# A change to a kernel

A Trainium2 kernel in Tile for eight cores. Each change is traced through the code before it is run; then its result is given, and at the end why.

## The inputs

From the reference program:

~~~python
kernel_name = 'mk_xattn_ffn_d1_seqx_r4_c97a85'
~~~

The reference program's inputs, by name, type and shape, before any split over the cores:

~~~text
x: bfloat16 [8, 512, 256]
ctx_1024: bfloat16 [8, 512, 256]
L0_xattn_w_igate: bfloat16 [4, 768]
L0_xattn_b_igate: bfloat16 [4]
L0_xattn_w_fgate: bfloat16 [4, 768]
L0_xattn_b_fgate: bfloat16 [4]
L0_xattn_ln_weight: bfloat16 [256]
L0_ffn_w_gate: bfloat16 [768, 256]
L0_ffn_w_up: bfloat16 [768, 256]
L0_ffn_w_down: bfloat16 [256, 768]
~~~

## The kernel

This version passes the check below.

~~~python
import math
import ml_dtypes
import numpy as np
import concourse.bass as bass
from concourse import mybir
from concourse.libnrt import CoreAddress
from concourse.replica_groups import get_dma_mask_from_physical, logical_to_physical_core_id
ALL = ("core_a", "core_b", "hbm")
GROUPS = [list(range(8))]
NEG = -1.0e30
SLOT = [1, 2, 3, 5, 6, 7]
def input_shard_spec():
    return {
        "x": (ALL, None, None),
        "ctx_1024": (ALL, None, None),
        "L0_ffn_w_down": (ALL, None),
    }
def _consts():
    eye = np.eye(128, dtype=np.float32)
    tri = np.triu(np.ones((128, 128), np.float32))
    mean = np.zeros((128, 2, 4), np.float32)
    for k in range(2):
        for e in range(2):
            mean[e * 64:e * 64 + 64, k, 2 * k + e] = 1.0 / 64
    cb = np.concatenate([eye, np.where(tri > 0, 0.0, NEG), tri, np.ones((128, 128)), mean.reshape(128, 8)], axis=1)
    rows = np.zeros((2, 4, 1796), np.float32)
    for h in range(4):
        rows[:, h, h * 128:(h + 1) * 128] = 1.0
        rows[:, h, 512 + h * 128:512 + (h + 1) * 128] = -1.0
        o = 1024 + (h // 2) * 128 + (h % 2) * 64
        rows[:, h, o:o + 64] = 1.0
        rows[:, h, 256 + o:256 + o + 64] = -1.0
        rows[:, h, 1664 + h] = 1.0
    rows[:, :, 1536:1664] = -1.0
    rows[:, :, 1668:1796] = 1.0
    neg = np.zeros((8, 1), np.float32)
    neg[4:] = -1.0
    return (eye, cb.astype(ml_dtypes.bfloat16), rows.reshape(8, 1796).astype(ml_dtypes.bfloat16), neg)
def kernel(tc, ins, outs):
    nc = tc.nc
    dt = mybir.dt
    f32, bf, i16, u16 = dt.float32, dt.bfloat16, dt.int16, dt.uint16
    OP, AF, AX = mybir.AluOpType, mybir.ActivationFunctionType, mybir.AxisListType
    V, S, G, T = nc.vector, nc.scalar, nc.gpsimd, nc.tensor
    x, ctx = ins["x"], ins["ctx_1024"]
    out = outs[0]
    cf_np, cb_np, c8_np, ng_np = _consts()
    cf_d = nc.inline_tensor(cf_np, name="const_f32")
    cb_d = nc.inline_tensor(cb_np, name="const_bf16")
    c8_d = nc.inline_tensor(c8_np, name="const_rows")
    ng_d = nc.inline_tensor(ng_np, name="const_neg")
    pid = nc.sync.partition_id()
    with tc.sbuf_pool(name="sb", bufs=1) as sb, tc.psum_pool(name="ps", bufs=1) as ps, \
            tc.sbuf_pool(name="wk", bufs=2) as wk:
        def tile(shape, dtype, name, pool=sb, **kw):
            return pool.tile(shape, dtype, name=name, **kw)
        def psA(shape, dtype=f32, name="psa"):
            return ps.tile(shape, dtype, name=name, tag="A", bufs=1)
        def psB(shape, dtype=f32, name="psb"):
            return ps.tile(shape, dtype, name=name, tag="B", bufs=2)
        def psC(shape, dtype=f32, name="psc"):
            return ps.tile(shape, dtype, name=name, tag="C", bufs=1)
        def psY(shape, dtype=f32, name="psy"):
            return ps.tile(shape, dtype, name=name, tag="Y", bufs=2)
        def psH(shape, dtype=f32, name="psh"):
            return ps.tile(shape, dtype, name=name, tag="H", bufs=2)
        xb = tile([128, 4, 256], bf, "xb")
        cx = tile([128, 4, 256], bf, "cx")
        cfs = tile([128, 128], f32, "cfs")
        cbs = tile([128, cb_np.shape[1]], bf, "cbs")
        c8s = tile([8, c8_np.shape[1]], bf, "c8s")
        ngs = tile([8, 1], f32, "ngs")
        wif = tile([8, 768], bf, "wif")
        brow = tile([1, 8], bf, "brow")
        x_v = x[0].rearrange("(c p) d -> p c d", p=128)
        c_v = ctx[0].rearrange("(c p) d -> p c d", p=128)
        lnw = tile([128, 256], bf, "lnw")
        wgu = tile([128, 2, 256], bf, "wgu")
        wd = tile([32, 768], bf, "wd")
        row = (pid * 6 // 8) * 128
        nc.sync.dma_start(out=xb[:, 0:2], in_=x_v[:, 0:2])
        nc.scalar.dma_start(out=cx[:], in_=c_v)
        nc.gpsimd.dma_start(out=cbs[:], in_=cb_d[:])
        nc.sync.dma_start(out=xb[:, 2:4], in_=x_v[:, 2:4])
        nc.scalar.dma_start(out=wif[0:4, :], in_=ins["L0_xattn_w_igate"][:, :])
        nc.scalar.dma_start(out=wif[4:8, :], in_=ins["L0_xattn_w_fgate"][:, :])
        S.preload_act_table_set("natural_log_exp_and_others")
        nc.sync.dma_start(out=wgu[:, 0, :], in_=ins["L0_ffn_w_gate"][bass.ds(row, 128), :])
        nc.sync.dma_start(out=wgu[:, 1, :], in_=ins["L0_ffn_w_up"][bass.ds(row, 128), :])
        nc.sync.dma_start(out=wd[:], in_=ins["L0_ffn_w_down"][:, :])
        nc.gpsimd.dma_start(out=cfs[:], in_=cf_d[:])
        nc.sync.dma_start(out=brow[:, 0:4], in_=ins["L0_xattn_b_igate"][:].unsqueeze(0))
        nc.sync.dma_start(out=brow[:, 4:8], in_=ins["L0_xattn_b_fgate"][:].unsqueeze(0))
        nc.gpsimd.dma_start(out=c8s[:], in_=c8_d[:])
        nc.gpsimd.dma_start(out=ngs[:], in_=ng_d[:])
        nc.gpsimd.dma_start(out=lnw[:], in_=ins["L0_xattn_ln_weight"][:].unsqueeze(0).to_broadcast([128, 256]))
        idf = cfs[:]
        idb, maskb, trib, oneb = (cbs[:, i * 128:(i + 1) * 128] for i in range(4))
        mean8 = cbs[:, 512:520].rearrange("p (k h) -> p k h", k=2)
        selc = c8s[:, 0:512]
        negsel = c8s[:, 512:1024].rearrange("k (h m) -> k h m", h=4)
        selp = c8s[:, 1024:1280].rearrange("k (h m) -> k h m", h=2)
        negselp = c8s[:, 1280:1536].rearrange("k (h m) -> k h m", h=2)
        negone8 = c8s[:, 1536:1664]
        eye8 = c8s[:, 1664:1668]
        warm = tile([128, 512], bf, "warm")
        V.memset(warm[:], 0.0)
        def keep_warm(n, pool_):
            dm = pool_([128, 512], f32, "dm")
            for _ in range(n):
                T.matmul(dm[:], lhsT=warm[:, 0:128], rhs=warm[:], start=True, stop=True)
        big8 = tile([8, 128], f32, "big8")
        V.memset(big8[:], -3.0e38)
        kTz = tile([128, 4, 512], bf, "kTz")
        V.memset(kTz[64:128, 0:4:2, :], 0.0)
        V.memset(kTz[0:64, 1:4:2, :], 0.0)
        sbd = tile([128, 3, 2, 2, 129], bf, "sbd")
        G.memset(sbd[:], 0.0)
        va = tile([128, 4, 4, 129], bf, "va")
        V.memset(va[:, :, :, 128:129], 1.0)
        cc = tile([128, 4], f32, "cc")
        V.memset(cc[:, 0:1], 1e-5)
        V.memset(cc[:, 3:4], 32768.0)
        V.memset(cc[:, 1:2], math.log(8.0))
        V.memset(cc[:, 2:3], math.log(math.sqrt(64e-5) * 8e-6))
        kps = [psC([128, 512], bf, "kps0"), psY([128, 512], bf, "kps1")]
        kT = tile([128, 2, 512], bf, "kT")
        wps = psA([128, 6, 8], bf, "wps")
        wT = tile([128, 6, 8], bf, "wT")
        st = tile([128, 4, 6], f32, "st")
        mv = tile([128, 4, 2], f32, "mv")
        xc = tile([128, 4, 256], bf, "xc")
        xps = [psH([128, 512], bf, f"xps{k}") for k in range(2)]
        xT = tile([128, 2, 512], bf, "xT")
        lnv = tile([128, 4], f32, "lnv")
        rstd = tile([128, 4], f32, "rstd")
        eb = tile([128, 4], f32, "eb")
        gp = psY([128, 3, 4, 8], f32, "gp")
        z = tile([128, 4, 8], f32, "z")
        na = tile([128, 4, 4], f32, "na")
        lf = tile([128, 4, 4], f32, "lf")
        lfs = tile([128, 2, 4, 4], bf, "lfs")
        ac = tile([128, 4, 2, 4], f32, "ac")
        asp = tile([128, 4, 2, 4], bf, "asp")
        pc = tile([128, 4, 4], f32, "pc")
        m = tile([8, 512], f32, "m")
        mh = tile([8, 512], bf, "mh")
        m8 = tile([8, 512], bf, "m8")
        a8 = tile([8, 512], bf, "a8")
        en = tile([128, 4, 4], f32, "en")
        lnh = tile([128, 4], f32, "lnh")
        w1 = tile([128, 256], f32, "w1")
        vm = tile([128, 4, 4], f32, "vm")
        rm = tile([8, 3, 4], bf, "rm")
        mr = m8[:, 127:511:128]
        wl = tile([128, 6, 4], f32, "wl")
        kw = tile([128, 6, 4, 64], bf, "kw")
        rt = tile([128, 2, 384], bf, "rt")
        qs = tile([128, 2, 384], bf, "qs")
        qkb = tile([128, 4, 4, 128], bf, "qkb")
        x1 = tile([128, 4, 256], f32, "x1")
        hm = tile([128, 4], f32, "hm")
        sh = tile([128, 704], bf, "sh")
        wall = tile([128, 8, 704], bf, "wall")
        def cs_(c):
            return slice(c * 128, (c + 1) * 128)
        class Quant:
            def __init__(self, w, nb, parts, nm):
                self.nb, self.parts, self.wv = nb, parts, w.rearrange("p (b e) -> p b e", e=32)
                self.am = tile([parts, nb], f32, "am" + nm)
                self.sc = tile([parts, nb], f32, "sc" + nm)
                self.iv = tile([parts, nb], f32, "iv" + nm)
                self.qi = tile([parts, nb, 32], i16, "qi" + nm)
                self.qb = tile([parts, nb, 32], bf, "qb" + nm)
                self.dq = tile([parts, nb, 32], bf, "dq" + nm)
            def bc(self, t):
                return t[:].unsqueeze(2).to_broadcast([self.parts, self.nb, 32])
            def amax(self):
                V.tensor_reduce(self.am[:], self.wv, AX.X, OP.max, apply_absolute_value=True)
            def scale(self):
                V.tensor_scalar(self.sc[:], self.am[:], 1.0 / 7.0, 1e-12, OP.mult, OP.max)
            def recip(self):
                V.reciprocal(self.iv[:], self.sc[:])
            def quant(self):
                V.tensor_tensor(self.qi[:], self.wv, self.bc(self.iv), OP.mult)
            def clip(self):
                V.tensor_scalar(self.qb[:], self.qi[:], -8.0, 7.0, OP.max, OP.min)
            def dequant(self):
                G.tensor_tensor(self.dq[:], self.qb[:], self.bc(self.sc), OP.mult)
            def flat(self):
                return self.dq[:].rearrange("p b e -> p (b e)")
        qg = Quant(wgu[:].rearrange("p a b -> p (a b)"), 16, 128, "g")
        qd = Quant(wd[:], 24, 32, "d")
        def w_transpose():
            gps = psC([128, 4, 128], bf, "gps")
            for a in range(4):
                T.transpose(gps[:, a, :], qg.flat()[:, a * 128:(a + 1) * 128], idb)
            S.copy(sh[:, 0:512], gps[:].rearrange("p a b -> p (a b)"))
            dps = psC([128, 6, 32], bf, "dps")
            for a in range(6):
                T.transpose(dps[:, a, :], qd.flat()[:, a * 128:(a + 1) * 128], idb[0:32, 0:32])
            S.copy(sh[:, 512:704], dps[:].rearrange("p a b -> p (a b)"))
        def w_gather():
            with tc.collective(replica_groups=GROUPS, shared_outs=[wall[:]], sems=1) as col:
                inc = col.remote_dma_broadcast_einops(wall[:], sh[:], remote_sem=col.sems[0], repeat="R p c -> S p R c")
                col.wait_inc(col.sems[0], inc, acquire=[wall[:]])
        def gm_local(parts, nm):
            loc = tile([128, 1], f32, "loc" + nm)
            V.tensor_reduce(loc[:], parts, AX.X, OP.max)
            tp = psA([128, 128], f32, "tp" + nm)
            T.matmul(tp[:], lhsT=loc[:].to_broadcast([128, 128]), rhs=idf, start=True, stop=True)
            return tp
        def gm_send(tp, nm):
            l1 = tile([128, 1], f32, "l1" + nm)
            V.tensor_reduce(l1[:], tp[:], AX.X, OP.max)
            ev = tile([128, 8], f32, "ev" + nm)
            with tc.collective(replica_groups=GROUPS, shared_outs=[ev[:]], sems=1) as col:
                inc = col.remote_dma_broadcast_einops(ev[:], l1[:], remote_sem=col.sems[0], repeat="R p c -> S p (R c)")
                col.wait_inc(col.sems[0], inc, acquire=[ev[:]])
            return ev
        def gm_scale(ev, nm, floor):
            jk = tile([128, 8], f32, "jk" + nm)
            s_ = tile([128, 1], f32, "scl" + nm)
            V.tensor_scalar(jk[:], ev[:], 1.0 / 32767.0, floor, OP.mult, OP.max, accum_out=s_[:])
            i_ = tile([128, 1], f32, "inv" + nm)
            V.reciprocal(i_[:], s_[:])
            return s_, i_
        gf = tile([128, 6, 512], f32, "gf")
        uf = tile([128, 6, 512], f32, "uf")
        gm = tile([128, 6], f32, "gm")
        um = tile([128, 6], f32, "um")
        hsg = tile([128, 1], f32, "hsg")
        gq = tile([128, 6, 512], i16, "gq")
        th = tile([128, 6, 512], f32, "th")
        sq = tile([128, 6, 512], u16, "sq")
        pf = tile([128, 6, 512], f32, "pf")
        uq = tile([128, 6, 512], i16, "uq")
        uqa = tile([128, 6, 512], i16, "uqa")
        pm = tile([128, 6], f32, "pm")
        f1 = tile([128, 1], f32, "f1")
        e1 = tile([128, 1], f32, "e1")
        pq = tile([128, 6, 512], i16, "pq")
        pqa = tile([128, 6, 512], i16, "pqa")
        om = tile([128, 6], f32, "om")
        f2 = tile([128, 1], f32, "f2")
        e2 = tile([128, 1], f32, "e2")
        so = tile([128, 1], f32, "so")
        oi = gq
        oq = tile([128, 6, 512], bf, "oq")
        ob = [tile([128, 256], bf, f"ob{c}") for c in range(4)]
        every = [tile([128, 8, 256], bf, f"every{c}") for c in range(4)]
        ring = [psB, psB, psC, psY, psY, psH]
        ring2 = [psB, psB, psC, psY]
        pts = {}
        def mm(mat, ic):
            pts[mat, ic] = pt = ring[ic]([128, 512], f32, f"gu{mat}{ic}")
            for k in range(2):
                T.matmul(pt[:], lhsT=wall[:, SLOT[ic], (mat * 2 + k) * 128:(mat * 2 + k + 1) * 128], rhs=xq[:, k, :],
                         start=(k == 0), stop=(k == 1))
            S.copy((gf, uf)[mat][:, ic, :], pt[:])
        def mx(mat, ic):
            V.tensor_reduce((gm, um)[mat][:, ic:ic + 1], pts[mat, ic][:], AX.X, OP.max, apply_absolute_value=True)
        def f_gq(ic):
            if ic == 0:
                S.activation(gq[:, ic, :], gf[:, ic, :], AF.Copy, scale=igv[:])
            else:
                G.tensor_scalar(gq[:, ic, :], gf[:, ic, :], igv[:], 1.0, OP.mult, OP.mult)
        def f_th(ic):
            S.activation(th[:, ic, :], gq[:, ic, :], AF.Tanh, scale=hsg[:])
        def f_sq(ic):
            if ic == 5:
                S.activation(sq[:, ic, :], th[:, ic, :], AF.Identity, scale=32768.0, bias=cc[:, 3:4])
            else:
                (V if ic == 0 else G).tensor_scalar(sq[:, ic, :], th[:, ic, :], 32768.0, 32768.0, OP.mult, OP.add)
        def f_pf(ic):
            V.tensor_tensor(pf[:, ic, :], gq[:, ic, :], sq[:, ic, :], OP.mult)
        def f_pm(ic):
            V.tensor_reduce(pm[:, ic:ic + 1], pf[:, ic, :], AX.X, OP.max, apply_absolute_value=True)
        def f_uqa(ic):
            S.activation(uqa[:, ic, :], uf[:, ic, :], AF.Abs, scale=iuv[:])
        def f_uq(ic):
            V.tensor_scalar(uq[:, ic, :], uf[:, ic, :], iuv[:], None, OP.mult)
        ENG = {mybir.EngineType.PE, mybir.EngineType.DVE, mybir.EngineType.Activation, mybir.EngineType.Pool}
        with tc.manual_schedule(engines=ENG):
            keep_warm(7, psB)
            for k in range(2):
                for c in range(4):
                    T.transpose(kps[k][:, cs_(c)], cx[:, c, k * 128:(k + 1) * 128], idb)
                S.copy(kT[:, k, :], kps[k][:])
                for e in range(2):
                    r = slice(e * 64, e * 64 + 64)
                    G.tensor_copy(kTz[r, 2 * k + e, :], kT[r, k, :])
            def ln_c(c):
                V.tensor_scalar(xc[:, c, :], xb[:, c, :], mv[:, c, 0:1], None, OP.subtract)
                for k in range(2):
                    T.transpose(xps[k][:, cs_(c)], xc[:, c, k * 128:(k + 1) * 128], idb)
            V.bn_stats(out=st[:, 0, :], in_=xb[:, 0, :])
            V.bn_stats(out=st[:, 1, :], in_=xb[:, 1, :])
            V.bn_aggr(out=mv[:, 0, :], in_=st[:, 0, :])
            V.bn_stats(out=st[:, 2, :], in_=xb[:, 2, :])
            V.bn_aggr(out=mv[:, 1, :], in_=st[:, 1, :])
            ln_c(0)
            V.bn_stats(out=st[:, 3, :], in_=xb[:, 3, :])
            ln_c(1)
            V.bn_aggr(out=mv[:, 2, :], in_=st[:, 2, :])
            V.bn_aggr(out=mv[:, 3, :], in_=st[:, 3, :])
            ln_c(2)
            ln_c(3)
            for k in range(6):
                T.transpose(wps[:, k, :], wif[:, k * 128:(k + 1) * 128], idb[0:8, 0:8])
            S.activation(lnv[:], mv[:, :, 1], AF.Ln, bias=cc[:, 0:1])
            V.tensor_copy(xT[:, 0, :], xps[0][:])
            S.copy(xT[:, 1, :], xps[1][:])
            V.tensor_copy(wT[:], wps[:])
            qg.amax()
            S.activation(rstd[:], lnv[:], AF.Exp, scale=-0.5)
            S.activation(eb[:], lnv[:], AF.Exp, scale=0.5, bias=cc[:, 2:3])
            keep_warm(2, psB)
            for c in range(4):
                T.matmul(gp[:, 0, c, :], lhsT=oneb[0:1, :], rhs=brow[:], start=(c == 0), stop=False)
                for k in range(4):
                    T.matmul(gp[:, 0, c, :], lhsT=kT[:, k % 2, cs_(c)], rhs=wT[:, 2 + k, :], start=False, stop=False)
            for c in range(4):
                for k in range(2):
                    T.matmul(gp[:, 1, c, :], lhsT=xT[:, k, cs_(c)], rhs=wT[:, k, :], start=False, stop=False)
            for c in range(4):
                for k in range(2):
                    T.matmul(gp[:, 2, c, 0:4], lhsT=kT[:, k, cs_(c)], rhs=mean8[:, k, :], start=False,
                             stop=(c == 3 and k == 1))
            V.tensor_scalar(lnh[:], lnv[:], -0.5, None, OP.mult)
            qg.scale()
            V.tensor_tensor(z[:], gp[:, 1], rstd[:].unsqueeze(2).to_broadcast([128, 4, 8]), OP.mult)
            qg.recip()
            V.tensor_tensor(z[:], gp[:, 0], z[:], OP.add)
            V.scalar_tensor_tensor(na[:], z[:, :, 4:8], -1.0, z[:, :, 4:8], OP.mult, OP.min)
            S.activation(na[:], na[:], AF.Exp)
            S.activation(na[:], na[:], AF.Ln, bias=1.0)
            V.tensor_copy(vm[:], gp[:, 2, :, 0:4])
            qg.quant()
            V.scalar_tensor_tensor(lfs[:, 0], z[:, :, 4:8], 0.0, na[:], OP.min, OP.subtract)
            V.scalar_tensor_tensor(lf[:], z[:, :, 4:8], 0.0, na[:], OP.min, OP.subtract)
            V.tensor_tensor(lfs[:, 1], lf[:], lfs[:, 0], OP.subtract)
            def scores(c, pool_):
                qk = pool_([128, 4, 128], f32, "qk")
                for h in range(4):
                    T.matmul(qk[:, h, :], lhsT=kTz[:, h, cs_(c)], rhs=xT[:, h // 2, cs_(c)], start=(h == 0), stop=(h == 3))
                S.copy(qkb[:, c], qk[:])
            lgs = {}
            def lg_mask(c):
                lgs[c] = psB([128, 4, 128], f32, "lg")
                T.matmul(lgs[c][:], lhsT=idb, rhs=maskb.unsqueeze(1).to_broadcast([128, 4, 128]), start=True, stop=False)
            def lg_a(c):
                T.matmul(lgs[c][:].rearrange("p h s -> p (h s)"), lhsT=a8[:, cs_(c)], rhs=selc, start=False, stop=False)
            def lg_m(c):
                for h in range(4):
                    T.matmul(lgs[c][:, h, :], lhsT=negsel[:, h, :], rhs=m8[:, cs_(c)], start=False, stop=(h == 3))
            scores(0, psH)
            scores(1, psC)
            scores(2, psH)
            pp = psY([128, 4, 4], f32, "pp")
            for part in range(2):
                T.matmul(pp[:], lhsT=trib, rhs=lfs[:, part], start=(part == 0), stop=False)
                for c in range(3):
                    T.matmul(pp[:, c + 1:4, :], lhsT=oneb,
                             rhs=lfs[:, part, c:c + 1, :].to_broadcast([128, 3 - c, 4]), start=False,
                             stop=(part == 1 and c == 2))
            lg_mask(0)
            lg_mask(1)
            qg.clip()
            qd.amax()
            V.tensor_tensor(ac[:], z[:, :, 0:4].unsqueeze(2).to_broadcast([128, 4, 2, 4]),
                            pp[:].unsqueeze(2).to_broadcast([128, 4, 2, 4]), OP.subtract)
            arp = psA([8, 512], f32, "arp")
            aps = psY([8, 512], bf, "aps")
            for c in range(4):
                T.transpose(arp[:, cs_(c)], ac[:, c].rearrange("p a h -> p (a h)"), idf)
            V.tensor_copy(asp[:, :, 0, :], ac[:, :, 0, :])
            V.tensor_tensor(asp[:, :, 1, :], ac[:, :, 0, :], asp[:, :, 0, :], OP.subtract)
            for c in range(4):
                T.transpose(aps[:, cs_(c)], asp[:, c].rearrange("p a h -> p (a h)"), idb)
            qd.scale()
            qd.recip()
            def scan(c):
                V.tensor_tensor_scan(m[:, cs_(c)], arp[:, cs_(c)], big8[:], m[:, c * 128 - 1:c * 128] if c else -3.0e38,
                                     OP.max, OP.max)
                S.copy(mh[:, cs_(c)], m[:, cs_(c)])
            def split(c):
                V.scalar_tensor_tensor(m8[:, cs_(c)], mh[:, cs_(c)], ngs[:], m[:, cs_(c)], OP.mult, OP.add)
            scan(0)
            S.copy(a8[:], aps[:])
            scan(1)
            split(0)
            scan(2)
            split(1)
            scan(3)
            split(2)
            S.copy(pc[:], pp[:])
            lg_a(0)
            lg_a(1)
            lg_m(0)
            lg_m(1)
            split(3)
            mc = psY([128, 4, 4], f32, "mc")
            def values(c):
                G.tensor_tensor(va[:, c, :, 0:64], cx[:, c, :].rearrange("p (h d) -> p h d", h=4),
                                vm[:, c, :].unsqueeze(2).to_broadcast([128, 4, 64]), OP.subtract)
                G.tensor_tensor(va[:, c, :, 64:128], va[:, c, :, 0:64], w1[:].rearrange("p (h d) -> p h d", h=4), OP.mult)
            G.tensor_scalar(w1[:], lnw[:], 1.0, 1.0, OP.mult, OP.add)
            values(0)
            values(1)
            qg.dequant()
            values(2)
            values(3)
            exs, cts, ys, sns, nns, vss, m2s, hxs = ({} for _ in range(8))
            hT = []
            def st_ex(c):
                exs[c] = tile([128, 4, 128], bf, f"ex{c}")
                S.activation(exs[c][:], lgs[c][:], AF.Exp)
            def st_ct(c):
                cts[c] = tile([128, 4, 128], bf, f"ct{c}")
                V.tensor_tensor(cts[c][:], exs[c][:], qkb[:, c], OP.mult)
            def st_y(c):
                ys[c] = y = psY([128, 4, 128], f32, "y")
                sns[c] = sn = psA([128, 4], f32, "sn")
                if c:
                    for p in range(2):
                        qc = qs[:, p, (c - 1) * 128:c * 128]
                        T.matmul(y[:, 2 * p:2 * p + 2, :], lhsT=qc, rhs=sbd[:, c - 1, p, :, 0:128], start=(p == 0), stop=False)
                        T.matmul(sn[:, 2 * p:2 * p + 2], lhsT=qc, rhs=sbd[:, c - 1, p, :, 128], start=(p == 0), stop=False)
                for h in range(4):
                    T.matmul(y[:, h, :], lhsT=cts[c][:, h, :], rhs=va[:, c, h, 0:128], start=(c == 0 and h == 0), stop=(h == 3))
                    T.matmul(sn[:, h:h + 1], lhsT=cts[c][:, h, :], rhs=va[:, c, h, 128:129], start=(c == 0 and h == 0), stop=(h == 3))
            def st_n(c):
                ysq = tile([128, 4, 64], f32, "ysq", wk)
                nn = tile([128, 4], f32, "nn", wk)
                vss[c] = vs = tile([128, 4], f32, "vs", wk)
                S.activation(ysq[:], ys[c][:, :, 0:64], AF.Square)
                V.scalar_tensor_tensor(nn[:], sns[c][:], -1.0, en[:, c, :], OP.mult, OP.max)
                V.tensor_tensor(nn[:], sns[c][:], nn[:], OP.max)
                S.activation(nn[:], nn[:], AF.Square, scale=math.sqrt(64e-5), bias=eb[:, c:c + 1])
                V.tensor_reduce(vs[:], ysq[:], AX.X, OP.add)
                V.tensor_tensor(vs[:], vs[:], nn[:], OP.add)
                S.activation(vs[:], vs[:], AF.Ln, scale=1.0 / 64)
                S.activation(vs[:], vs[:], AF.Exp, scale=-0.5)
            def st_x1(c):
                if c < 3:
                    yw = tile([128, 4, 64], f32, "yw", wk)
                    V.tensor_tensor(yw[:], ys[c][:, :, 64:128], vss[c][:].unsqueeze(2).to_broadcast([128, 4, 64]), OP.mult)
                    G.tensor_tensor(x1[:, c, :], yw[:].rearrange("p h d -> p (h d)"), xb[:, c, :], OP.add)
                    return
                for h in range(4):
                    hs = slice(h * 64, (h + 1) * 64)
                    V.scalar_tensor_tensor(x1[:, c, hs], ys[c][:, h, 64:128], vss[c][:, h:h + 1], xb[:, c, hs], OP.mult, OP.add)
            def st_bn(c):
                s2 = tile([128, 6], f32, "s2", wk)
                m2 = tile([128, 2], f32, "m2", wk)
                r2 = tile([128, 1], f32, "r2", wk)
                m2s[c] = (m2, r2)
                V.bn_stats(out=s2[:], in_=x1[:, c, :])
                V.bn_aggr(out=m2[:], in_=s2[:])
                S.activation(r2[:], m2[:, 1:2], AF.Ln, bias=cc[:, 0:1])
                S.activation(r2[:], r2[:], AF.Exp, scale=-0.5)
            def st_hx(c):
                m2, r2 = m2s[c]
                hxs[c] = hx = tile([128, 256], f32, "hx", wk)
                if not hT:
                    hT.extend(psH([128, 512], f32, f"hT{k}") for k in range(2))
                if c < 3:
                    nmr = tile([128, 1], f32, "nmr", wk)
                    G.tensor_scalar(nmr[:], m2[:, 0:1], r2[:], -1.0, OP.mult, OP.mult)
                    G.tensor_scalar(hx[:], x1[:, c, :], r2[:], nmr[:], OP.mult, OP.add)
                else:
                    V.tensor_scalar(hx[:], x1[:, c, :], m2[:, 0:1], r2[:], OP.subtract, OP.mult)
            def st_hm(c):
                V.tensor_reduce(hm[:, c:c + 1], hxs[c][:], AX.X, OP.max, apply_absolute_value=True)
            def st_hT(c):
                for k in range(2):
                    T.transpose(hT[k][:, cs_(c)], hxs[c][:, k * 128:(k + 1) * 128], idf)
            def st_kw(i, engs):
                o = i * (i - 1) // 2
                for j in range(i):
                    engs[j].tensor_tensor(kw[:, o + j, :, :], cx[:, j, :].rearrange("p (h d) -> p h d", h=4),
                                          wl[:, o + j, :].unsqueeze(2).to_broadcast([128, 4, 64]), OP.mult)
            def st_state(i):
                o = i * (i - 1) // 2
                for p in range(2):
                    sp = psC([128, 2, 129], f32, "sp")
                    for j in range(i):
                        T.matmul(sp[:], lhsT=kw[:, o + j, 2 * p:2 * p + 2, :].rearrange("p h d -> p (h d)"),
                                 rhs=va[:, j, 2 * p:2 * p + 2, :], start=(j == 0), stop=(j == i - 1))
                    S.copy(sbd[0:64, i - 1, p, 0, :], sp[0:64, 0, :])
                    S.copy(sbd[64:128, i - 1, p, 1, :], sp[64:128, 1, :])
            st_ex(0)
            V.tensor_tensor(rm[:], mr.unsqueeze(2).to_broadcast([8, 3, 4]),
                            eye8.unsqueeze(1).to_broadcast([8, 3, 4]), OP.mult)
            st_ex(1)
            st_ct(0)
            for c in range(4):
                T.matmul(mc[:, c, :], lhsT=m8[:, cs_(c)], rhs=eye8, start=(c == 0), stop=(c == 3))
            rb = psA([128, 3, 4], f32, "rb")
            T.matmul(rb[:], lhsT=negone8, rhs=rm[:].rearrange("k i h -> k (i h)"), start=True, stop=True)
            for i in range(1, 4):
                o = i * (i - 1) // 2
                V.tensor_tensor(wl[:, o:o + i, :], ac[:, 0:i, 0, :], rb[:, i - 1:i, :].to_broadcast([128, i, 4]), OP.add)
            V.tensor_tensor(en[:], pc[:], mc[:], OP.add)
            V.tensor_tensor(en[:], en[:], lnh[:].unsqueeze(2).to_broadcast([128, 4, 4]), OP.add)
            S.activation(wl[:], wl[:], AF.Exp)
            S.activation(en[:], en[:], AF.Exp, scale=-1.0, bias=cc[:, 1:2])
            st_y(0)
            rps = []
            for p in range(2):
                rp = psH([128, 384], f32, "rtp")
                T.matmul(rp[:], lhsT=negselp[:, p, :], rhs=m8[:, 128:512], start=True, stop=False)
                T.matmul(rp[:].rearrange("p (i s) -> p i s", i=3), lhsT=selp[:, p, :],
                         rhs=mr.unsqueeze(2).to_broadcast([8, 3, 128]), start=False, stop=True)
                rps.append(rp)
            st_ct(1)
            st_kw(1, [V])
            qd.quant()
            qd.clip()
            qd.dequant()
            st_n(0)
            S.activation(rt[:, 0, :], rps[0][:], AF.Exp)
            S.activation(rt[:, 1, :], rps[1][:], AF.Exp)
            st_state(1)
            lg_mask(2)
            lg_a(2)
            lg_m(2)
            st_ex(2)
            w_transpose()
            w_gather()
            V.tensor_tensor(qs[:], xT[:, :, 128:512], rt[:], OP.mult)
            scores(3, psC)
            st_kw(2, [V, G])
            st_y(1)
            lg_mask(3)
            lg_a(3)
            lg_m(3)
            st_x1(0)
            st_ct(2)
            st_n(1)
            st_ex(3)
            st_state(2)
            st_kw(3, [V, G, G])
            st_y(2)
            st_bn(0)
            st_x1(1)
            st_n(2)
            st_state(3)
            st_ct(3)
            st_hx(0)
            st_y(3)
            st_bn(1)
            st_x1(2)
            st_n(3)
            st_hx(1)
            st_hT(0)
            st_hm(0)
            st_x1(3)
            st_bn(2)
            st_hx(2)
            st_hT(1)
            st_bn(3)
            st_hm(1)
            st_hx(3)
            st_hT(2)
            st_hT(3)
            st_hm(2)
            st_hm(3)
            S.preload_act_table_set("exp_and_others")
            sx, ix = gm_scale(gm_send(gm_local(hm[:], "x"), "x"), "x", 1e-12)
            xi = tile([128, 2, 512], i16, "xi")
            xq = tile([128, 2, 512], bf, "xq")
            S.activation(xi[:, 0, :], hT[0][:], AF.Copy, scale=ix[:])
            V.tensor_scalar(xi[:, 1, :], hT[1][:], ix[:], None, OP.mult)
            for k in range(2):
                V.tensor_scalar(xq[:, k, :], xi[:, k, :], sx[:], None, OP.mult)
            for ic in range(6):
                mm(0, ic)
                mx(0, ic)
            for ic in range(5):
                mm(1, ic)
            tpg = gm_local(gm[:], "g")
            mx(1, 0)
            evg = gm_send(tpg, "g")
            mm(1, 5)
            mx(1, 1)
            mx(1, 2)
            sg, igv = gm_scale(evg, "g", 1e-12)
            V.tensor_scalar(hsg[:], sg[:], 0.5, None, OP.mult)
            f_gq(0)
            f_gq(1)
            f_gq(2)
            f_th(0)
            f_th(1)
            mx(1, 3)
            mx(1, 4)
            mx(1, 5)
            tpu = gm_local(um[:], "u")
            f_sq(0)
            f_pf(0)
            evu = gm_send(tpu, "u")
            f_sq(1)
            f_gq(3)
            f_th(2)
            f_pm(0)
            f_sq(2)
            f_gq(4)
            f_th(3)
            f_pf(1)
            f_pm(1)
            su, iuv = gm_scale(evu, "u", 1e-12)
            f_sq(3)
            f_gq(5)
            f_th(4)
            f_pf(2)
            f_pm(2)
            f_uqa(0)
            f_sq(4)
            f_th(5)
            f_pf(3)
            f_pm(3)
            f_sq(5)
            f_uqa(1)
            f_pf(4)
            f_pm(4)
            f_uqa(2)
            f_uqa(3)
            f_pf(5)
            f_pm(5)
            f_uqa(4)
            f_uqa(5)
            tpp = gm_local(pm[:], "p")
            V.tensor_scalar(f1[:], sg[:], 1.0 / 65536.0, None, OP.mult)
            V.tensor_scalar(e1[:], sg[:], 1e12 / 65536.0, None, OP.mult)
            V.reciprocal(e1[:], e1[:])
            evp = gm_send(tpp, "p")
            for ic in range(6):
                f_uq(ic)
            sp_, cp = gm_scale(evp, "p", e1[:])
            for ic in range(6):
                S.activation(pqa[:, ic, :], pf[:, ic, :], AF.Abs, scale=cp[:])
                G.tensor_scalar(pq[:, ic, :], pf[:, ic, :], cp[:], 1.0, OP.mult, OP.mult)
                jo = tile([128, 512], bf, "jo", wk)
                V.tensor_tensor_reduce(jo[:], pqa[:, ic, :], uqa[:, ic, :], 1.0, 0.0, OP.mult, OP.max, om[:, ic:ic + 1])
            tpo = gm_local(om[:], "o")
            V.scalar_tensor_tensor(f2[:], sp_[:], f1[:], su[:], OP.mult, OP.mult)
            V.tensor_scalar(e2[:], f2[:], 1e12, None, OP.mult)
            V.reciprocal(e2[:], e2[:])
            evo = gm_send(tpo, "o")
            for c in range(2):
                cs = cs_(c)
                V.tensor_tensor(gf[:, :, cs], pq[:, :, cs], uq[:, :, cs], OP.mult)
            s_o, co = gm_scale(evo, "o", e2[:])
            def quant_o(c):
                cs = cs_(c)
                if c < 2:
                    V.tensor_scalar(oi[:, :, cs], gf[:, :, cs], co[:], None, OP.mult)
                else:
                    V.scalar_tensor_tensor(oi[:, :, cs], pq[:, :, cs], co[:], uq[:, :, cs], OP.mult, OP.mult)
                S.copy(oq[:, :, cs], oi[:, :, cs])
            def down(c):
                pts[c] = pt = ring2[c]([128, 256], f32, f"dn{c}")
                for ic in range(6):
                    T.matmul(pt[:], lhsT=oq[:, ic, cs_(c)], rhs=wall[:, :, 512 + ic * 32:512 + (ic + 1) * 32],
                             start=(ic == 0), stop=(ic == 5))
            def final(c):
                V.scalar_tensor_tensor(ob[c][:], pts[c][:], so[:], x1[:, c, :], OP.mult, OP.add)
            quant_o(0)
            V.tensor_tensor(so[:], s_o[:], f2[:], OP.mult)
            quant_o(1)
            down(0)
            quant_o(2)
            final(0)
            down(1)
            quant_o(3)
            final(1)
            down(2)
            final(2)
            down(3)
            final(3)
        with tc.collective(replica_groups=GROUPS, shared_outs=[e[:] for e in every], sems=4) as col:
            for arm in tc.SwitchCoreId([mybir.EngineType.Pool], n=128):
                rank = arm.logical % 8
                base = arm.logical - rank
                root = logical_to_physical_core_id(base, 0)
                if rank:
                    peer = CoreAddress.from_physical(root)
                    mask = get_dma_mask_from_physical(logical_to_physical_core_id(arm.logical, 0), root)
                    for c in range(4):
                        col.remote_dma(every[c][:, rank], ob[c][:], remote_sem=col.sems[c], pid=peer.pnc,
                                       routing_id=peer.rid, dma_engine_mask=mask)
                else:
                    tot = sum(bin(get_dma_mask_from_physical(logical_to_physical_core_id(base + r, 0), root)).count("1")
                              for r in range(1, 8))
                    col.wait_entry_barrier(synchronizes=[e[:] for e in every])
                    for c in range(4):
                        col.wait_inc(col.sems[c], tot, acquire=[every[c][:]])
        out_v = out.rearrange("r (c p) d -> c p r d", p=128)
        with tc.If(pid == 0):
            for c in range(4):
                nc.sync.dma_start(out=out_v[c, :, 0, :], in_=ob[c][:])
            for c in range(4):
                nc.sync.dma_start(out=out_v[c, :, 1:8, :], in_=every[c][:, 1:8, :])
~~~

## The check

Each version is built for the chip and then run in the instruction-level simulator with its race detector on. The run must end, and the outputs must be finite and agree with the reference within bounds. A version can fail by a data race, a semaphore race, a deadlock, NaN or inf, wrong values, a read of memory that it has not written, or a refusal by the build. The simulator fills memory that was never written with NaN and refuses most reads of bytes that still belong to an earlier tile. Tile gives a tile its slot at its first write; tiles of one tag take their slots in the order in which the code first writes them, while other ready work may be reordered; a deadlock over slots is found when the kernel is built.

## Change 1, to the kernel above

~~~diff
--- before.py
+++ after.py
@@ -51,7 +51,7 @@
     ng_d = nc.inline_tensor(ng_np, name="const_neg")
     pid = nc.sync.partition_id()
     with tc.sbuf_pool(name="sb", bufs=1) as sb, tc.psum_pool(name="ps", bufs=1) as ps, \
-            tc.sbuf_pool(name="wk", bufs=2) as wk:
+            tc.sbuf_pool(name="wk", bufs=2) as wkp:
         def tile(shape, dtype, name, pool=sb, **kw):
             return pool.tile(shape, dtype, name=name, **kw)
         def psA(shape, dtype=f32, name="psa"):
@@ -71,7 +71,8 @@
         c8s = tile([8, c8_np.shape[1]], bf, "c8s")
         ngs = tile([8, 1], f32, "ngs")
         wif = tile([8, 768], bf, "wif")
-        brow = tile([1, 8], bf, "brow")
+        brow = tile([1, 12], bf, "brow")
+        V.memset(brow[:, 8:12], 0.0)
         x_v = x[0].rearrange("(c p) d -> p c d", p=128)
         c_v = ctx[0].rearrange("(c p) d -> p c d", p=128)
         lnw = tile([128, 256], bf, "lnw")
@@ -79,12 +80,13 @@
         wd = tile([32, 768], bf, "wd")
         row = (pid * 6 // 8) * 128
         nc.sync.dma_start(out=xb[:, 0:2], in_=x_v[:, 0:2])
+        nc.gpsimd.dma_start(out=cbs[:, 0:128], in_=cb_d[:, 0:128])
+        nc.scalar.dma_start(out=wif[0:4, :], in_=ins["L0_xattn_w_igate"][:, :])
+        nc.sync.dma_start(out=xb[:, 2:4], in_=x_v[:, 2:4])
         nc.scalar.dma_start(out=cx[:], in_=c_v)
-        nc.gpsimd.dma_start(out=cbs[:], in_=cb_d[:])
-        nc.sync.dma_start(out=xb[:, 2:4], in_=x_v[:, 2:4])
-        nc.scalar.dma_start(out=wif[0:4, :], in_=ins["L0_xattn_w_igate"][:, :])
         nc.scalar.dma_start(out=wif[4:8, :], in_=ins["L0_xattn_w_fgate"][:, :])
         S.preload_act_table_set("natural_log_exp_and_others")
+        nc.gpsimd.dma_start(out=cbs[:, 128:], in_=cb_d[:, 128:])
         nc.sync.dma_start(out=wgu[:, 0, :], in_=ins["L0_ffn_w_gate"][bass.ds(row, 128), :])
         nc.sync.dma_start(out=wgu[:, 1, :], in_=ins["L0_ffn_w_up"][bass.ds(row, 128), :])
         nc.sync.dma_start(out=wd[:], in_=ins["L0_ffn_w_down"][:, :])
@@ -135,7 +137,8 @@
         lnv = tile([128, 4], f32, "lnv")
         rstd = tile([128, 4], f32, "rstd")
         eb = tile([128, 4], f32, "eb")
-        gp = psY([128, 3, 4, 8], f32, "gp")
+        gp = psY([128, 2, 4, 12], f32, "gp")
+        wk = tile([128, 2, 12], bf, "wk")
         z = tile([128, 4, 8], f32, "z")
         na = tile([128, 4, 4], f32, "na")
         lf = tile([128, 4, 4], f32, "lf")
@@ -312,30 +315,31 @@
             V.tensor_copy(xT[:, 0, :], xps[0][:])
             S.copy(xT[:, 1, :], xps[1][:])
             V.tensor_copy(wT[:], wps[:])
+            V.tensor_copy(wk[:, :, 0:8], wT[:, 2:4, :])
+            V.tensor_copy(wk[:, :, 8:12], mean8)
             qg.amax()
+            qd.amax()
             S.activation(rstd[:], lnv[:], AF.Exp, scale=-0.5)
             S.activation(eb[:], lnv[:], AF.Exp, scale=0.5, bias=cc[:, 2:3])
-            keep_warm(2, psB)
-            for c in range(4):
-                T.matmul(gp[:, 0, c, :], lhsT=oneb[0:1, :], rhs=brow[:], start=(c == 0), stop=False)
-                for k in range(4):
-                    T.matmul(gp[:, 0, c, :], lhsT=kT[:, k % 2, cs_(c)], rhs=wT[:, 2 + k, :], start=False, stop=False)
+            T.matmul(gp[:, 0], lhsT=oneb[0:1, :], rhs=brow[:].unsqueeze(1).to_broadcast([1, 4, 12]),
+                     start=True, stop=False)
             for c in range(4):
                 for k in range(2):
-                    T.matmul(gp[:, 1, c, :], lhsT=xT[:, k, cs_(c)], rhs=wT[:, k, :], start=False, stop=False)
+                    T.matmul(gp[:, 0, c, :], lhsT=kT[:, k, cs_(c)], rhs=wk[:, k, :], start=False, stop=False)
+                    T.matmul(gp[:, 0, c, 0:8], lhsT=kT[:, k, cs_(c)], rhs=wT[:, 4 + k, :], start=False, stop=False)
             for c in range(4):
                 for k in range(2):
-                    T.matmul(gp[:, 2, c, 0:4], lhsT=kT[:, k, cs_(c)], rhs=mean8[:, k, :], start=False,
+                    T.matmul(gp[:, 1, c, 0:8], lhsT=xT[:, k, cs_(c)], rhs=wT[:, k, :], start=False,
                              stop=(c == 3 and k == 1))
             V.tensor_scalar(lnh[:], lnv[:], -0.5, None, OP.mult)
             qg.scale()
-            V.tensor_tensor(z[:], gp[:, 1], rstd[:].unsqueeze(2).to_broadcast([128, 4, 8]), OP.mult)
+            V.tensor_tensor(z[:], gp[:, 1, :, 0:8], rstd[:].unsqueeze(2).to_broadcast([128, 4, 8]), OP.mult)
             qg.recip()
-            V.tensor_tensor(z[:], gp[:, 0], z[:], OP.add)
+            V.tensor_tensor(z[:], gp[:, 0, :, 0:8], z[:], OP.add)
             V.scalar_tensor_tensor(na[:], z[:, :, 4:8], -1.0, z[:, :, 4:8], OP.mult, OP.min)
             S.activation(na[:], na[:], AF.Exp)
             S.activation(na[:], na[:], AF.Ln, bias=1.0)
-            V.tensor_copy(vm[:], gp[:, 2, :, 0:4])
+            V.tensor_copy(vm[:], gp[:, 0, :, 8:12])
             qg.quant()
             V.scalar_tensor_tensor(lfs[:, 0], z[:, :, 4:8], 0.0, na[:], OP.min, OP.subtract)
             V.scalar_tensor_tensor(lf[:], z[:, :, 4:8], 0.0, na[:], OP.min, OP.subtract)
@@ -355,6 +359,7 @@
                 for h in range(4):
                     T.matmul(lgs[c][:, h, :], lhsT=negsel[:, h, :], rhs=m8[:, cs_(c)], start=False, stop=(h == 3))
             scores(0, psH)
+            scores(3, psA)
             scores(1, psC)
             scores(2, psH)
             pp = psY([128, 4, 4], f32, "pp")
@@ -367,7 +372,6 @@
             lg_mask(0)
             lg_mask(1)
             qg.clip()
-            qd.amax()
             V.tensor_tensor(ac[:], z[:, :, 0:4].unsqueeze(2).to_broadcast([128, 4, 2, 4]),
                             pp[:].unsqueeze(2).to_broadcast([128, 4, 2, 4]), OP.subtract)
             arp = psA([8, 512], f32, "arp")
@@ -380,6 +384,7 @@
                 T.transpose(aps[:, cs_(c)], asp[:, c].rearrange("p a h -> p (a h)"), idb)
             qd.scale()
             qd.recip()
+            qd.quant()
             def scan(c):
                 V.tensor_tensor_scan(m[:, cs_(c)], arp[:, cs_(c)], big8[:], m[:, c * 128 - 1:c * 128] if c else -3.0e38,
                                      OP.max, OP.max)
@@ -411,6 +416,7 @@
             qg.dequant()
             values(2)
             values(3)
+            qd.dequant()
             exs, cts, ys, sns, nns, vss, m2s, hxs = ({} for _ in range(8))
             hT = []
             def st_ex(c):
@@ -431,20 +437,22 @@
                     T.matmul(y[:, h, :], lhsT=cts[c][:, h, :], rhs=va[:, c, h, 0:128], start=(c == 0 and h == 0), stop=(h == 3))
                     T.matmul(sn[:, h:h + 1], lhsT=cts[c][:, h, :], rhs=va[:, c, h, 128:129], start=(c == 0 and h == 0), stop=(h == 3))
             def st_n(c):
-                ysq = tile([128, 4, 64], f32, "ysq", wk)
-                nn = tile([128, 4], f32, "nn", wk)
-                vss[c] = vs = tile([128, 4], f32, "vs", wk)
+                ysq = tile([128, 4, 64], f32, "ysq", wkp)
+                nn = tile([128, 4], f32, "nn", wkp)
+                vss[c] = vs = tile([128, 4], f32, "vs", wkp)
                 S.activation(ysq[:], ys[c][:, :, 0:64], AF.Square)
                 V.scalar_tensor_tensor(nn[:], sns[c][:], -1.0, en[:, c, :], OP.mult, OP.max)
                 V.tensor_tensor(nn[:], sns[c][:], nn[:], OP.max)
                 S.activation(nn[:], nn[:], AF.Square, scale=math.sqrt(64e-5), bias=eb[:, c:c + 1])
                 V.tensor_reduce(vs[:], ysq[:], AX.X, OP.add)
                 V.tensor_tensor(vs[:], vs[:], nn[:], OP.add)
+            def st_n2(c):
+                vs = vss[c]
                 S.activation(vs[:], vs[:], AF.Ln, scale=1.0 / 64)
                 S.activation(vs[:], vs[:], AF.Exp, scale=-0.5)
             def st_x1(c):
                 if c < 3:
-                    yw = tile([128, 4, 64], f32, "yw", wk)
+                    yw = tile([128, 4, 64], f32, "yw", wkp)
                     V.tensor_tensor(yw[:], ys[c][:, :, 64:128], vss[c][:].unsqueeze(2).to_broadcast([128, 4, 64]), OP.mult)
                     G.tensor_tensor(x1[:, c, :], yw[:].rearrange("p h d -> p (h d)"), xb[:, c, :], OP.add)
                     return
@@ -452,9 +460,9 @@
                     hs = slice(h * 64, (h + 1) * 64)
                     V.scalar_tensor_tensor(x1[:, c, hs], ys[c][:, h, 64:128], vss[c][:, h:h + 1], xb[:, c, hs], OP.mult, OP.add)
             def st_bn(c):
-                s2 = tile([128, 6], f32, "s2", wk)
-                m2 = tile([128, 2], f32, "m2", wk)
-                r2 = tile([128, 1], f32, "r2", wk)
+                s2 = tile([128, 6], f32, "s2", wkp)
+                m2 = tile([128, 2], f32, "m2", wkp)
+                r2 = tile([128, 1], f32, "r2", wkp)
                 m2s[c] = (m2, r2)
                 V.bn_stats(out=s2[:], in_=x1[:, c, :])
                 V.bn_aggr(out=m2[:], in_=s2[:])
@@ -462,11 +470,11 @@
                 S.activation(r2[:], r2[:], AF.Exp, scale=-0.5)
             def st_hx(c):
                 m2, r2 = m2s[c]
-                hxs[c] = hx = tile([128, 256], f32, "hx", wk)
+                hxs[c] = hx = tile([128, 256], f32, "hx", wkp)
                 if not hT:
                     hT.extend(psH([128, 512], f32, f"hT{k}") for k in range(2))
                 if c < 3:
-                    nmr = tile([128, 1], f32, "nmr", wk)
+                    nmr = tile([128, 1], f32, "nmr", wkp)
                     G.tensor_scalar(nmr[:], m2[:, 0:1], r2[:], -1.0, OP.mult, OP.mult)
                     G.tensor_scalar(hx[:], x1[:, c, :], r2[:], nmr[:], OP.mult, OP.add)
                 else:
@@ -484,7 +492,7 @@
             def st_state(i):
                 o = i * (i - 1) // 2
                 for p in range(2):
-                    sp = psC([128, 2, 129], f32, "sp")
+                    sp = (psC if i == 3 else psH)([128, 2, 129], f32, "sp")
                     for j in range(i):
                         T.matmul(sp[:], lhsT=kw[:, o + j, 2 * p:2 * p + 2, :].rearrange("p h d -> p (h d)"),
                                  rhs=va[:, j, 2 * p:2 * p + 2, :], start=(j == 0), stop=(j == i - 1))
@@ -493,20 +501,12 @@
             st_ex(0)
             V.tensor_tensor(rm[:], mr.unsqueeze(2).to_broadcast([8, 3, 4]),
                             eye8.unsqueeze(1).to_broadcast([8, 3, 4]), OP.mult)
+            qd.clip()
             st_ex(1)
-            st_ct(0)
+            rb = psA([128, 3, 4], f32, "rb")
+            T.matmul(rb[:], lhsT=negone8, rhs=rm[:].rearrange("k i h -> k (i h)"), start=True, stop=True)
             for c in range(4):
                 T.matmul(mc[:, c, :], lhsT=m8[:, cs_(c)], rhs=eye8, start=(c == 0), stop=(c == 3))
-            rb = psA([128, 3, 4], f32, "rb")
-            T.matmul(rb[:], lhsT=negone8, rhs=rm[:].rearrange("k i h -> k (i h)"), start=True, stop=True)
-            for i in range(1, 4):
-                o = i * (i - 1) // 2
-                V.tensor_tensor(wl[:, o:o + i, :], ac[:, 0:i, 0, :], rb[:, i - 1:i, :].to_broadcast([128, i, 4]), OP.add)
-            V.tensor_tensor(en[:], pc[:], mc[:], OP.add)
-            V.tensor_tensor(en[:], en[:], lnh[:].unsqueeze(2).to_broadcast([128, 4, 4]), OP.add)
-            S.activation(wl[:], wl[:], AF.Exp)
-            S.activation(en[:], en[:], AF.Exp, scale=-1.0, bias=cc[:, 1:2])
-            st_y(0)
             rps = []
             for p in range(2):
                 rp = psH([128, 384], f32, "rtp")
@@ -514,58 +514,67 @@
                 T.matmul(rp[:].rearrange("p (i s) -> p i s", i=3), lhsT=selp[:, p, :],
                          rhs=mr.unsqueeze(2).to_broadcast([8, 3, 128]), start=False, stop=True)
                 rps.append(rp)
+            for i in range(1, 4):
+                o = i * (i - 1) // 2
+                V.tensor_tensor(wl[:, o:o + i, :], ac[:, 0:i, 0, :], rb[:, i - 1:i, :].to_broadcast([128, i, 4]), OP.add)
+            V.tensor_tensor(en[:], pc[:], mc[:], OP.add)
+            st_ct(0)
+            V.tensor_tensor(en[:], en[:], lnh[:].unsqueeze(2).to_broadcast([128, 4, 4]), OP.add)
+            S.activation(wl[:], wl[:], AF.Exp)
+            S.activation(en[:], en[:], AF.Exp, scale=-1.0, bias=cc[:, 1:2])
+            st_y(0)
+            for p in range(2):
+                S.activation(rt[:, p, :], rps[p][:], AF.Exp)
             st_ct(1)
             st_kw(1, [V])
-            qd.quant()
-            qd.clip()
-            qd.dequant()
-            st_n(0)
-            S.activation(rt[:, 0, :], rps[0][:], AF.Exp)
-            S.activation(rt[:, 1, :], rps[1][:], AF.Exp)
-            st_state(1)
+            st_kw(2, [V, G])
             lg_mask(2)
             lg_a(2)
             lg_m(2)
+            st_n(0)
+            V.tensor_tensor(qs[:], xT[:, :, 128:512], rt[:], OP.mult)
+            st_state(1)
+            st_n2(0)
             st_ex(2)
-            w_transpose()
-            w_gather()
-            V.tensor_tensor(qs[:], xT[:, :, 128:512], rt[:], OP.mult)
-            scores(3, psC)
-            st_kw(2, [V, G])
+            st_x1(0)
             st_y(1)
             lg_mask(3)
             lg_a(3)
             lg_m(3)
-            st_x1(0)
+            st_kw(3, [V, G, G])
+            st_n(1)
+            st_state(2)
             st_ct(2)
-            st_n(1)
+            st_n2(1)
             st_ex(3)
-            st_state(2)
-            st_kw(3, [V, G, G])
-            st_y(2)
             st_bn(0)
             st_x1(1)
+            st_y(2)
+            w_transpose()
+            st_hx(0)
             st_n(2)
             st_state(3)
             st_ct(3)
-            st_hx(0)
-            st_y(3)
+            st_n2(2)
+            w_gather()
             st_bn(1)
             st_x1(2)
+            st_y(3)
+            st_hm(0)
+            st_hT(0)
+            st_hx(1)
+            st_bn(2)
             st_n(3)
-            st_hx(1)
-            st_hT(0)
-            st_hm(0)
+            st_n2(3)
+            st_hm(1)
+            st_hT(1)
+            st_hx(2)
             st_x1(3)
-            st_bn(2)
-            st_hx(2)
-            st_hT(1)
             st_bn(3)
-            st_hm(1)
+            st_hm(2)
+            st_hT(2)
             st_hx(3)
-            st_hT(2)
             st_hT(3)
-            st_hm(2)
             st_hm(3)
             S.preload_act_table_set("exp_and_others")
             sx, ix = gm_scale(gm_send(gm_local(hm[:], "x"), "x"), "x", 1e-12)
@@ -641,7 +650,7 @@
             for ic in range(6):
                 S.activation(pqa[:, ic, :], pf[:, ic, :], AF.Abs, scale=cp[:])
                 G.tensor_scalar(pq[:, ic, :], pf[:, ic, :], cp[:], 1.0, OP.mult, OP.mult)
-                jo = tile([128, 512], bf, "jo", wk)
+                jo = tile([128, 512], bf, "jo", wkp)
                 V.tensor_tensor_reduce(jo[:], pqa[:, ic, :], uqa[:, ic, :], 1.0, 0.0, OP.mult, OP.max, om[:, ic:ic + 1])
             tpo = gm_local(om[:], "o")
             V.scalar_tensor_tensor(f2[:], sp_[:], f1[:], su[:], OP.mult, OP.mult)
~~~

### Trace

1. The hunks in order:
- The pool variable `wk` becomes `wkp`.
- `brow` grows to [1, 12] and gets a memset of columns 8:12.
- The `cbs` DMA is split at column 128, and `cx` and `wif` move on their queues.
- `gp` becomes [128, 2, 4, 12] (tag Y), and an SBUF tile `wk` [128, 2, 12] appears.
- The gate matmuls are merged, `keep_warm(2, psB)` is removed, and the reads of `gp` are re-indexed.
- `scores(3)` moves up to tag A.
- `qd.amax`, `qd.quant`, `qd.dequant` and `qd.clip` move separately.
- `st_n` is split into `st_n` and `st_n2`.
- `st_state` uses tag H for i = 1, 2 and tag C for i = 3.
- `rb`, `rps`, `wl`, `en`, `st_ct(0)` and the stages of the recurrence are reordered.
- `jo` uses `wkp`.

2. Name `wk`. Does a call still pass the new tile as a pool? The pool users are `ysq`, `nn`, `vs`, `yw`, `s2`, `m2`, `r2`, `hx`, `nmr` and `jo`. Each appears in the diff with `wkp`. No old use remains.

3. `brow` and the constants. The DMAs write `brow[:, 0:4]` and `brow[:, 4:8]`, and `V.memset(brow[:, 8:12], 0.0)` writes the rest, so all 12 columns are written before the matmul. `cbs` has 4*128 + 8 = 520 columns, and `0:128` with `128:` covers them. The transposes need only `idb`; `mean8` lies in the second part, and Tile derives that wait.

4. `gp` arithmetic. The bias matmul writes `gp[:, 0]` as 4*12 = 48 columns with `start=True`; `rhs` is [1, 4, 12] and `lhsT` is [1, 128], so the shapes agree. The old k = 0..3 paired kT 0,1,0,1 with wT 2,3,4,5. The new pairs are kT[k] with `wk[:, k, 0:8]` (wT 2+k) and kT[k] with `wT[:, 4 + k, :]`, the same four products. Columns 8:12 hold 0 plus the two mean products, which `vm` reads.

5. Bits for `gp[:, 1]`. Its first matmul has `start=False`. The Trainium skill (PSUM) states that a `first_mm` matmul clears the bits of the whole 2 KiB bank on the 32-partition quadrants it writes, here all four, and that a later matmul without `first_mm` overwrites where a bit is clear. For each c, k = 0 therefore overwrites and k = 1 adds. The four columns 8:12 of `gp[:, 1]` are never written, but `z` reads `gp[:, 1, :, 0:8]` only. This place closes.

6. Slots of A and C. The order on A begins `wps`, `scores(3)`, `arp`, `rb`, `sn` 0 to 3. `wps` ends with the copy to `wT`, and the score tile ends with the ScalarE copy to `qkb[:, 3]` that follows it at once. The order on C begins `kps0`, `scores(1)`, `gps`, `dps`, then two `sp` of i = 3, each of these evacuated by ScalarE right after its writer. No cycle appears.

7. Slots of H, Y and B. H begins `xps` 0,1, `scores(0)`, `scores(2)`, `rtp` 0,1, `sp` of i = 1 twice, `sp` of i = 2 twice, `hT` 0,1. The `rt` exponentials precede `st_state(1)`, and `hT` is first written in `st_hT(0)`, after `st_state(2)`. On Y, `y2` needs `y0` released by `st_x1(0)`, and `y3` needs `st_x1(1)`; both are issued earlier. On B, `dm`, `lg0`, `lg1` alternate, `lg2` follows `st_ex(0)` and `lg3` follows `st_ex(1)`. These close.

8. Split of `st_n`. `vs` has two slots: `vs2` needs `st_x1(0)`, and `vs3` needs `st_x1(1)`. Both precede. Each `st_n2(c)` stands before `st_x1(c)`, so the inverse root is applied first. `hx2` needs `st_hm(0)` and `st_hT(0)`, which come before `st_hx(2)`.

9. The pieces of `qd`. Who writes each tile before its reader?
- `amax` writes `am`, after `qg.amax()`.
- `scale` writes `sc` and `recip` writes `iv`, after the `aps` transposes.
- `quant` writes `qi` directly after `qd.recip()`.
- `dequant` runs `G.tensor_tensor(self.dq[:], self.qb[:], self.bc(self.sc), OP.mult)`, now after `values(3)`.
- `clip` runs `V.tensor_scalar(self.qb[:], self.qi[:], -8.0, 7.0, OP.max, OP.min)`, now after the `rm` product, between `st_ex(0)` and `st_ex(1)`.

10. Is the `clip` call really later than `dequant`? The text runs `values(2)`, `values(3)`, `qd.dequant()`, then the dictionaries and the definitions of `st_ex` to `st_state`, then `st_ex(0)`, the `rm` product, `qd.clip()`. The definitions emit nothing. So `dequant` is emitted first.

11. Could another line write `qb` of `qd` earlier? `self.qb = tile([parts, nb, 32], bf, "qb" + nm)` makes "qbd" for `qd` and "qbg" for `qg`. `qg.clip()` writes only the latter. The old block `qd.quant()`, `qd.clip()`, `qd.dequant()` is removed, and no second `clip` on `qd` exists.

12. Could Tile put the `clip` first? Dependencies follow the order of emission: a read followed by a write is a write-after-read, so `clip` would be made to wait for `dequant`, never the reverse. The block is also under `tc.manual_schedule` with Pool and DVE listed. The read of `qbd` (32 partitions, 24*32 bf16) therefore precedes the first write of that tile, at which it would receive its slot. This is on every schedule and every core.

13. Downstream, `w_transpose()` would carry `dq` into `sh[:, 512:704]` and `w_gather()` would send it; the offending read itself comes earlier.

14. Weighing. The accumulation, the slots and the renamed pool hold. The certain fault is `qd.dequant()` reading `qb` ahead of `qd.clip()`, its only writer. The forecast is a refused read of memory that was never written, met before any wrong or non-finite output.

Verdict before the run: it reads memory that it has not written, or goes out of bounds (chance of passing: 3 in 100).

### Result

The version read memory that it had not written, or went out of bounds.

~~~text
concourse.bass_interp.WorkerFailure: Worker process crashed during simulation: 1 (exit code 1), 2 (exit code 1), 3 (exit code 1), 4 (exit code 1), 5 (exit code 1), 6 (exit code 1), 7 (exit code 1), 8 (exit code 1)
Worker 1 raised RuntimeError: Attempt to read data for sbuf tensor qbd_201 (id: 68) accessed memory that's uninitialized
(The other workers' errors are in this exception's `raised`, and on stderr.)
~~~

## Trying a fix

Steps 9 to 12 found it: `qbd_201` is `self.qb` of `qd`, read by `qd.dequant()` ahead of `qd.clip()`, on all 8 workers. The repair must emit the read after that write. Moving `qd.dequant()` keeps the change's order on Vector and on Pool.

~~~diff
--- before.py
+++ after.py
@@ -417,5 +417,4 @@
             values(2)
             values(3)
-            qd.dequant()
             exs, cts, ys, sns, nns, vss, m2s, hxs = ({} for _ in range(8))
             hT = []
@@ -503,4 +502,5 @@
                             eye8.unsqueeze(1).to_broadcast([8, 3, 4]), OP.mult)
             qd.clip()
+            qd.dequant()
             st_ex(1)
             rb = psA([128, 3, 4], f32, "rb")
~~~

`qi`, `qb` and `dq` of `qd` are now written in that order, and `w_transpose()` reads `dq` later. No Pool instruction stands between the old and new places of `qd.dequant()`, so the queues keep their order and no slot or byte is added. What remains is a fault the crash hid, in the reordered stages; a pass is likely. Chance of passing: 90 in 100.

The patched version passed the check.

The run confirms that the patched version builds, ends and agrees with the reference; it was not run on a chip. The patch cures the fault: the multiply now reads clipped values. It gives up only the call's place directly after `values(3)`, and Pool's queue keeps its order. Moving `qd.clip()` up behind `qd.quant()` would be another place to mend.

## Why change 1 failed

As step 12 says, Tile takes dependencies from the order of emission, so a read emitted before a tile's only writer is never made to wait for it. Before the change the adjacent calls `qd.quant()`, `qd.clip()`, `qd.dequant()` kept the order right. On a chip, by the code, the multiply would take whatever the SBUF held, and `w_gather` would send the result to all cores; that was not run.

The trace in hindsight. The forecast was right. Steps 9 to 12 decided it: the list of writers and readers, the emission order, the check for another writer, and the direction of the dependency. The pass of the patched version settles, for the simulator, the doubts on `gp` accumulation in steps 4 and 5. The downstream stages of step 13 were not reached, since the run stopped at the read, as that step allowed.

To carry over. When a chain of stages such as quant, clip and dequant is pulled apart and its calls are moved separately, list the new emission order of each call and check that every tile is written before its first reader.
